# A change to a kernel

A Trainium2 kernel in raw Bass. Each change is traced through the code before it is run; then its result is given, and at the end why.

## The inputs

From the reference program:

~~~python
kernel_name = 'mk_adj_seq_d2_adj_r2_4c0839'
_drawn_inputs = setup_inputs
def setup_inputs(seed: int=0):
    np.random.seed(seed)
    _w = jnp.asarray
    def _rec_inputs():
        import jax
        import jax.numpy as jnp
        _gk = jax.random.key(seed)
        x = -0.0005207 + 1.001 * jax.random.normal(jax.random.fold_in(_gk, 1), (8, 2048, 128), jnp.float32)
        _a = jax.random.bernoulli(jax.random.fold_in(_gk, 2), 0.000976562, (8, 2048, 2048))
        _a = jnp.logical_or(_a, jnp.swapaxes(_a, -1, -2))
        _a = jnp.logical_or(_a, jnp.eye(2048, dtype=bool))
        _af = _a.astype(jnp.float32)
        _af = _af * jax.random.uniform(jax.random.fold_in(_gk, 3), (8, 2048, 2048), jnp.float32, 0.05, 1)
        adj = _af
        return (x, adj)
    x, adj = _rec_inputs()
    def _L0_gnn_setup():
        import jax, jax.numpy as jnp
        import numpy as np
        ALPHA = 0.2
        key = jax.random.key(seed)
        ks = jax.random.split(key, 6)
        B, N, F_IN, F_OUT = (4, 2048, 128, 128)
        return {'input': jax.random.normal(ks[0], (B, N, F_IN), dtype=jnp.float32), 'adj': jax.random.uniform(ks[1], (B, N, N), dtype=jnp.float32), 'W': jax.random.normal(ks[2], (F_IN, F_OUT), dtype=jnp.float32) * (np.sqrt(2.0) / np.sqrt(F_IN)), 'a1': jax.random.normal(ks[3], (F_OUT, 1), dtype=jnp.float32) * 0.1, 'a2': jax.random.normal(ks[4], (F_OUT, 1), dtype=jnp.float32) * 0.1, 'bias': jax.random.normal(ks[5], (N, F_OUT), dtype=jnp.float32) * 0.02}
    _L0_gnn_all = _L0_gnn_setup()
    _L0_gnn_in = {k: v for k, v in _L0_gnn_all.items() if k in ('W', 'a1', 'a2', 'bias')}
    del _L0_gnn_all
    def _L1_gnn_setup():
        import jax, jax.numpy as jnp
        import numpy as np
        BN_EPS = 1e-05
        key = jax.random.key(seed)
        k1, k2, k3, k4 = jax.random.split(key, 4)
        B, N, F = (4, 2048, 128)
        x = jax.random.normal(k1, (B, N, F), dtype=jnp.float32)
        adj = jax.random.uniform(k2, (B, N, N), dtype=jnp.float32)
        W = jax.random.normal(k3, (F, F), dtype=jnp.float32) * (1.0 / np.sqrt(F))
        b = jax.random.normal(k4, (F,), dtype=jnp.float32) * 0.01
        gamma = jnp.ones((F,), dtype=jnp.float32)
        beta = jnp.zeros((F,), dtype=jnp.float32)
        return {'x': x, 'adj': adj, 'W': W, 'b': b, 'gamma': gamma, 'beta': beta}
    _L1_gnn_all = _L1_gnn_setup()
    _L1_gnn_in = {k: v for k, v in _L1_gnn_all.items() if k in ('W', 'b', 'gamma', 'beta')}
    del _L1_gnn_all
    return {'x': x, 'adj': adj, 'L0_gnn_W': _L0_gnn_in['W'], 'L0_gnn_a1': _L0_gnn_in['a1'], 'L0_gnn_a2': _L0_gnn_in['a2'], 'L0_gnn_bias': _L0_gnn_in['bias'], 'L1_gnn_W': _L1_gnn_in['W'], 'L1_gnn_b': _L1_gnn_in['b'], 'L1_gnn_gamma': _L1_gnn_in['gamma'], 'L1_gnn_beta': _L1_gnn_in['beta']}
def setup_inputs(seed=0):
    import zlib
    import numpy as np
    out = dict(_drawn_inputs(seed))
    spreads = {'L1_gnn_gamma': (1.0, 0.2), 'L1_gnn_beta': (0.0, 0.1)}
    factors = {'L0_gnn_bias': 2.853, 'L1_gnn_b': 8.0}
    for name, (base, spread) in spreads.items():
        noise = np.random.default_rng([zlib.crc32(name.encode()), seed]).standard_normal(out[name].shape)
        drawn = base * np.exp(spread * noise) if base else spread * noise
        out[name] = jnp.asarray(drawn.astype(out[name].dtype))
    for name, factor in factors.items():
        out[name] = (out[name] * factor).astype(out[name].dtype)
    return out
~~~

## The kernel

This version passes the check below.

~~~python
from contextlib import ExitStack
import concourse.bass as bass
from concourse import mybir
F32 = mybir.dt.float32
F32R = mybir.dt.float32r
ALU = mybir.AluOpType
ACT = mybir.ActivationFunctionType
ALPHA = 0.2
BN_EPS = 1e-5
P = 128
FA1, FA2, FB2 = 2, 0, 1
SCRATCH = 1024
class Batch:
    def __init__(self, n, half, par):
        self.n, self.half, self.par = n, half, par
    def next(self):
        return Batch(self.n + 1, self.half if self.par == 0 else self.half + 1, 1 - self.par)
    def prev(self):
        return Batch(self.n - 1, self.half if self.par == 1 else self.half - 1, 1 - self.par)
def build(nc, adjT, xT, biasT, W, WT, a12, W1, b1, gamma, beta, outT):
    B, F, N = xT.shape
    NT = N // P
    CH = 512
    NC = N // CH
    TC = CH // P
    PRE = 2
    SLOTS = NT + PRE
    LEAD = 3
    ER = 4
    SPLIT = [1, 3, 5, 7, 9, 11, 13, 15]
    WHOLE = [t for t in range(NT) if t not in SPLIT]
    NS = NC * len(SPLIT)
    SIGMA = list(range(PRE, NT - 2)) + [1, NT - 2, NT - 1, 0]
    assert NT % ER == 0 and len(SPLIT) % 2 == 0 and NT - 1 in SPLIT and 0 in WHOLE
    assert F == P and B == 8 and NT == 16 and sorted(SIGMA) == list(range(NT))
    def slot_of(par, t):
        return NT + t if (par and t < PRE) else t
    X_STAGE = {0: slot_of(1, 0), 1: slot_of(1, 1), **{b: NT + 1 - b for b in range(2, B)}}
    STAGED = set(X_STAGE.values())
    with ExitStack() as ctx:
        def sb(name, shape, dt=F32):
            return ctx.enter_context(nc.sbuf_tensor(name, shape, dt))
        def sb_two_types(name, name_r, shape):
            place = -(-nc.sbuf_base // 32) * 32
            tensor = sb(name, shape)
            return tensor, nc.alloc_sbuf_tensor_at(name_r, shape, F32R, offset=place)
        def sem(name):
            return ctx.enter_context(nc.semaphore(name))
        f1_rows = nc.dram_tensor("f1_rows", [B, N], F32, kind="Internal").ap()
        xp_dram = nc.dram_tensor("xp_dram", [B, P, N], F32, kind="Internal").ap()
        y_dram = nc.dram_tensor("y_dram", [B, P, N], F32, kind="Internal").ap()
        slots = [sb(f"adj_slot{s}", [P, N]) for s in range(SLOTS)]
        scores, exp_lo = zip(*[sb_two_types(f"scores{e}", f"exp_lo{e}", [P, N]) for e in range(ER)])
        f1_all = [sb("f1_even", [P, N]), sb("f1_odd", [P, N])]
        region = [sb("region_even", [P, N]), sb("region_odd", [P, N])]
        exp_hi = [sb(f"exp_hi{c}", [P, CH], F32R) for c in range(NC)]
        hz, hz_lo = zip(*[sb_two_types(f"hz{e}", f"hz_lo{e}", [P, P]) for e in range(ER)])
        hz_hi = [sb(f"hz_hi{e}", [P, P], F32R) for e in range(2)]
        w_sb = sb("w_sb", [P, P])
        w1_sb = sb("w1_sb", [P, P])
        b1_sb = sb("b1_sb", [P, P])
        a12_sb = sb("a12_sb", [P, 2])
        wa_sb = sb("wa_sb", [P, 3])
        f12 = sb("f12", [P, B, NT, 2])
        mx = sb("mx", [P, ER])
        neg_mx = sb("neg_mx", [P, ER])
        zsum = sb("zsum", [P, ER])
        rz = sb("rz", [P, ER])
        stats = sb("stats", [P, B, NC, 6])
        mv = sb("mv", [P, 2])
        gb = sb("gb", [P, 2])
        eps = sb("eps", [P, 1])
        bn = sb("bn", [P, 4])
        wt_sb = scores[ER - 1][:, 0:P]
        ident = region[1][:, 0:P]
        f1_row = region[1][0:(B - 1) * NT, P:2 * P]
        wa1_cols = region[1][:, 2 * P:3 * P]
        fa1 = region[1][:, 3 * P:3 * P + (B - 1) * NT]
        acc0 = [ctx.enter_context(nc.psum_tensor(f"acc0_{c}", [P, CH], F32)) for c in range(NC)]
        acc1 = [ctx.enter_context(nc.psum_tensor(f"acc1_{c}", [P, CH], F32)) for c in range(NC)]
        slot_loaded = [sem(f"slot_loaded{s}") for s in range(SLOTS)]
        wt_loaded, w_loaded, w1_loaded = sem("wt_loaded"), sem("w_loaded"), sem("w1_loaded")
        a12_loaded, b1_loaded = sem("a12_loaded"), sem("b1_loaded")
        bias_loaded = [sem(f"bias_loaded{c}") for c in range(NC)]
        gb_loaded = sem("gb_loaded")
        f1_stored, f1_loaded = sem("f1_stored"), [sem("f1_loaded_even"), sem("f1_loaded_odd")]
        x_loaded = [sem(f"x_loaded{c}") for c in range(NC)]
        xp_stored = [sem(f"xp_stored{c}") for c in range(NC)]
        y_stored = [sem(f"y_stored{c}") for c in range(NC)]
        out_stored = sem("out_stored")
        wa_mm, f1_mm, f_mm, f_turned = sem("wa_mm"), sem("f1_mm"), sem("f_mm"), sem("f_turned")
        h_mm, sup_mm = sem("h_mm"), sem("sup_mm")
        whole_used = sem("whole_used")
        split_used = sem("split_used")
        l1_tile, l1_chunk = sem("l1_tile"), sem("l1_chunk")
        f1_out = sem("f1_out")
        hi_done, lo_done = sem("hi_done"), sem("lo_done")
        relu_out, neg_done, exp_done = sem("relu_out"), sem("neg_done"), sem("exp_done")
        h_out, y_out, sqrt_done, relu_done = sem("h_out"), sem("y_out"), sem("sqrt_done"), sem("relu_done")
        wa_out, f_out, row_out = sem("wa_out"), sem("f_out"), sem("row_out")
        leaky_done, score_begun = sem("leaky_done"), sem("score_begun")
        max_done, rz_done = sem("max_done"), sem("rz_done")
        xp_done, sup_out, stats_done = sem("xp_done"), sem("sup_out"), sem("stats_done")
        eps_set, mv_done, bn_done, sum_done = sem("eps_set"), sem("mv_done"), sem("bn_done"), sem("sum_done")
        hz_scaled = sem("hz_scaled")
        ident_set, hz_done, xb_done = sem("ident_set"), sem("hz_done"), sem("xb_done")
        def cols(c):
            return slice(c * CH, (c + 1) * CH)
        def tile_cols(t):
            return slice(t * P, (t + 1) * P)
        def adj_value(bt, t):
            if t == 0:
                return 16 * (bt.half + 1 + bt.par)
            if t < PRE:
                return 16 * (bt.n + 1)
            return 16 * (bt.n + 1 + (t in STAGED))
        def chunk_count(bt, t, c):
            return NS * bt.n + NC * SPLIT.index(t) + c + 1
        def wait_l0(eng, bt, t):
            if t in SPLIT:
                eng.wait_ge(split_used, chunk_count(bt, t, NC - 1))
            else:
                eng.wait_ge(whole_used, len(WHOLE) * bt.n + WHOLE.index(t) + 1)
        def wait_l1(eng, bt, k):
            if k == NT - 1:
                eng.wait_ge(l1_chunk, NC * (bt.n + 1))
            else:
                eng.wait_ge(l1_tile, (NT - 1) * bt.n + k + 1)
        def wait_ring(eng, bt, t):
            if t >= ER:
                wait_l0(eng, bt, t - ER)
            elif not is_first(bt):
                wait_l0(eng, bt.prev(), t - ER + NT)
        def is_first(bt):
            return isinstance(bt.n, int) and bt.n == 0
        def is_last(bt):
            return isinstance(bt.n, int) and bt.n == B - 1
        def steps(eng, step):
            step(Batch(0, 0, 0))
            with eng.Fori(0, (B - 2) // 2) as i:
                step(Batch(2 * i + 1, i, 1))
                step(Batch(2 * i + 2, i + 1, 0))
            step(Batch(B - 1, (B - 1) // 2, 1))
        loads = [(y_dram, b, "y") for b in range(B - 1)]
        order = [x for b in range(B - 1) for x in (("y", b), ("xp", b))] + [("xp", B - 1)]
        places = list(range(PRE)) + [slot_of(1, t) for t in SIGMA]
        home = dict(zip(order, places))
        earlier = {s: 0 for s in range(SLOTS)}
        for b in range(B):
            for t in range(NT):
                earlier[slot_of(b % 2, t)] += 1
        for s in STAGED:
            earlier[s] += 1
        for b in range(2, B):
            earlier[slot_of(b % 2, 1)] += 1
        block = ctx.enter_context(nc.Block())
        @block.sync
        def _(sp):
            def load_adj(bt, t):
                s = slot_of(bt.par, t)
                sp.dma_start(slots[s][:, :], adjT[bt.n, tile_cols(t), :]).then_inc(slot_loaded[s], 16)
            def load_x(b, s):
                sp.dma_start(slots[s][:, :], xT[b]).then_inc(slot_loaded[s], 16)
            def load_residual(bt, c):
                sp.wait_ge(hz_done, NT * bt.n + TC * (c + 1))
                sp.dma_start(region[bt.par][:, cols(c)], xT[bt.n][:, cols(c)]).then_inc(x_loaded[c], 16)
            def load_bias(bt):
                sp.wait_ge(leaky_done, NT * (bt.n + 1))
                for c in range(NC):
                    sp.dma_start(f1_all[bt.par][:, cols(c)], biasT[:, cols(c)]).then_inc(bias_loaded[c], 16)
            def store_xp(bt):
                for c in range(NC):
                    sp.wait_ge(xp_done, NC * bt.n + c + 1)
                    sp.dma_start(xp_dram[bt.n][:, cols(c)], region[bt.par][:, cols(c)]).then_inc(xp_stored[c], 16)
            def step(bt):
                nx = bt.next()
                if is_first(bt):
                    for k in range(NT):
                        if k + 1 >= NT:
                            continue
                        t = k + 1
                        if t > 2:
                            sp.wait_ge(relu_out, t - 1)
                        if t < B:
                            load_x(t, X_STAGE[t])
                        if t in STAGED:
                            sp.wait_ge(f_mm, NT + 1 - t + 1)
                        load_adj(bt, t)
                    sp.wait_ge(h_mm, NC)
                    load_adj(nx, 0)
                    for c in range(NC - 1):
                        load_residual(bt, c)
                    load_bias(bt)
                    load_residual(bt, NC - 1)
                else:
                    pv = bt.prev()
                    for k, t in enumerate(SIGMA):
                        wait_l1(sp, pv, k)
                        if t >= PRE:
                            load_adj(bt, t)
                        elif not is_last(bt):
                            if t == 1:
                                load_x(nx.n, slot_of(nx.par, 1))
                            else:
                                load_adj(nx, 0)
                        if k == 7:
                            load_residual(bt, 0)
                        if k == 11:
                            load_residual(bt, 1)
                        if k == 14:
                            load_residual(bt, 2)
                        if k == 14:
                            load_bias(bt)
                    load_residual(bt, 3)
                    for c in range(NC):
                        sp.wait_ge(y_out, NC * pv.n + c + 1)
                        sp.dma_start(y_dram[pv.n][:, cols(c)], region[pv.par][:, cols(c)]).then_inc(y_stored[c], 16)
                store_xp(bt)
                if not is_last(bt):
                    sp.wait_ge(h_mm, NC * (nx.n + 1))
                    load_adj(nx, 1)
            sp.dma_start(wt_sb[:, :], WT).then_inc(wt_loaded, 16)
            sp.dma_start(a12_sb[:, :], a12).then_inc(a12_loaded, 16)
            load_x(0, X_STAGE[0])
            sp.dma_start(w_sb[:, :], W).then_inc(w_loaded, 16)
            load_adj(Batch(0, 0, 0), 0)
            sp.dma_start(w1_sb[:, :], W1).then_inc(w1_loaded, 16)
            sp.dma_start(b1_sb[:, :], b1.partition_broadcast(P)).then_inc(b1_loaded, 16)
            sp.dma_start(gb[:, 0:1], gamma).then_inc(gb_loaded, 16)
            sp.dma_start(gb[:, 1:2], beta).then_inc(gb_loaded, 16)
            steps(sp, step)
            for c in range(NC):
                sp.wait_ge(y_stored[c], 16 * (B - 1))
                sp.wait_ge(xp_stored[c], 16 * B)
            for n, (what, b) in enumerate(order):
                if n >= PRE:
                    wait_l1(sp, Batch(B - 1, (B - 1) // 2, 1), n - PRE)
                s = home[what, b]
                src = y_dram if what == "y" else xp_dram
                sp.dma_start(slots[s][:, :], src[b]).then_inc(slot_loaded[s], 16)
            for b in [B - 1, *range(B - 1)]:
                n = 0 if b == B - 1 else b + 1
                sp.wait_ge(sum_done, n + 1)
                sp.dma_start(outT[b], slots[home["xp", b]][:, :]).then_inc(out_stored, 16)
            sp.wait_ge(out_stored, 16 * B)
        @block.tensor
        def _(pe):
            def f_columns(b):
                pe.wait_ge(slot_loaded[X_STAGE[b]], 16)
                if b > 0:
                    pe.wait_ge(f_out, b)
                for t in range(NT):
                    mm = pe.matmul(acc1[0][:, 3 * t:3 * t + 3], slots[X_STAGE[b]][:, tile_cols(t)], wa_sb[:, :],
                                   start=True, stop=True)
                mm.then_inc(f_mm, 1)
            def turn_f1():
                pe.wait_ge(f_out, B)
                pe.wait_ge(ident_set, 2)
                pe.transpose(acc1[1][0:(B - 1) * NT, 0:P], fa1, ident[:, :]).then_inc(f_turned, 1)
            def make_h(bt, x, banks, c):
                if not isinstance(bt.n, int) or bt.n >= 2:
                    pe.wait_ge(y_out, NC * (bt.n - 2) + c + 1)
                for q in range(TC):
                    mm = pe.matmul(banks[c][:, tile_cols(q)], x[:, tile_cols(TC * c + q)], w_sb[:, :],
                                   start=True, stop=True)
                mm.then_inc(h_mm, 1)
            def wait_acc0(bt, t, c):
                if t == 0 and is_first(bt):
                    pe.wait_ge(h_out, c + 1)
                elif t == 0:
                    pe.wait_ge(sup_out, NC * (bt.n - 1) + c + 1)
            def layer0(bt, t):
                e = t % ER
                pe.wait_ge(exp_done, NT * bt.n + t + 1)
                pe.wait_ge(hz_done, NT * bt.n + t + 1)
                for c in range(NC):
                    wait_acc0(bt, t, c)
                    mm = pe.matmul(acc0[c][:, :], hz[e][:, :], scores[e][:, cols(c)],
                                   start=(t == 0), stop=(t == NT - 1))
                    if t in SPLIT:
                        mm.then_inc(split_used, 1)
                if t in WHOLE:
                    mm.then_inc(whole_used, 1)
            def layer0_split(bt, t):
                e, m = t % ER, SPLIT.index(t)
                pe.wait_ge(hz_done, NT * bt.n + t + 1)
                for c in range(NC):
                    pe.wait_ge(lo_done, chunk_count(bt.prev(), t, c))
                    pe.matmul(acc0[c][:, :], hz_lo[e][:, :], exp_hi[c][:, :], start=False, stop=False)
                    pe.matmul(acc0[c][:, :], hz_hi[m % 2][:, :], exp_hi[c][:, :], start=False, stop=False)
                    pe.matmul(acc0[c][:, :], hz_hi[m % 2][:, :], exp_lo[e][:, cols(c)], start=False,
                              stop=(t == NT - 1)).then_inc(split_used, 1)
            def make_support(bt, c):
                pe.wait_ge(xp_done, NC * bt.n + c + 1)
                for q in range(TC):
                    mm = pe.matmul(acc0[c][:, tile_cols(q)], region[bt.par][:, tile_cols(TC * c + q)], w1_sb[:, :],
                                   start=True, stop=True)
                mm.then_inc(sup_mm, 1)
            def layer1(bt, k, last=False):
                t = SIGMA[k]
                if k == 0 or t % TC == 0:
                    pe.wait_ge(sup_out, NC * bt.n + t // TC + 1)
                for c in range(NC):
                    if k == 0 and not last:
                        pe.wait_ge(h_out, NC * (bt.n + 1) + c + 1)
                    elif k == 0:
                        pe.wait_ge(y_out, NC * (bt.n - 1) + c + 1)
                    mm = pe.matmul(acc1[c][:, :], region[bt.par][:, tile_cols(t)],
                                   slots[slot_of(bt.par, t)][:, cols(c)], start=(k == 0), stop=(k == NT - 1))
                    if k == NT - 1:
                        mm.then_inc(l1_chunk, 1)
                if k < NT - 1:
                    mm.then_inc(l1_tile, 1)
            def step(bt):
                nx = bt.next()
                ahead = 0
                for t in range(NT):
                    if is_first(bt):
                        if t + 1 < B:
                            f_columns(t + 1)
                    else:
                        while ahead < min(t + (LEAD if t > 0 else LEAD - 1), NT):
                            layer1(bt.prev(), ahead)
                            ahead += 1
                    if t in SPLIT and not is_first(bt):
                        layer0_split(bt, t)
                    else:
                        layer0(bt, t)
                    if is_first(bt) and t == B - 1:
                        turn_f1()
                if is_first(bt):
                    pe.wait_ge(row_out, 1)
                    pe.wait_ge(slot_loaded[X_STAGE[1]], 16)
                elif not is_last(bt):
                    pe.wait_ge(slot_loaded[slot_of(nx.par, 1)], 16 * nx.n)
                for c in range(NC):
                    if not is_last(bt):
                        make_h(nx, slots[slot_of(nx.par, 1)], acc1, c)
                    make_support(bt, c)
            pe.wait_ge(wt_loaded, 16)
            pe.wait_ge(a12_loaded, 16)
            pe.matmul(acc1[2][:, 0:2], wt_sb, a12_sb[:, :], start=True, stop=True).then_inc(wa_mm, 1)
            pe.wait_ge(slot_loaded[X_STAGE[0]], 16)
            pe.wait_ge(wa_out, 4)
            for c in range(NC):
                pe.matmul(acc0[c][:, :], wa1_cols, slots[X_STAGE[0]][:, cols(c)], start=True, stop=True)\
                    .then_inc(f1_mm, 1)
            f_columns(0)
            pe.wait_ge(w_loaded, 16)
            for c in range(NC):
                pe.wait_ge(f1_out, c + 1)
                make_h(Batch(0, 0, 0), slots[X_STAGE[0]], acc0, c)
            pe.wait_ge(w1_loaded, 16)
            steps(pe, step)
            for k in range(NT):
                layer1(Batch(B - 1, (B - 1) // 2, 1), k, last=True)
        @block.scalar
        def _(act):
            def store_f1():
                act.wait_ge(row_out, 1)
                act.dma_start(f1_rows[1:B].rearrange("b (t p) -> (b t) p", p=P), f1_row).then_inc(f1_stored, 16)
            def load_f1(bt):
                act.wait_ge(f1_stored, 16)
                if not (isinstance(bt.n, int) and bt.n < 2):
                    act.wait_ge(xb_done, NC * (bt.n - 1))
                act.dma_start(f1_all[bt.par][:, :], f1_rows[bt.n].partition_broadcast(P)).then_inc(f1_loaded[bt.par], 16)
            def positive_part(bt, t):
                if t == 0 and not is_first(bt):
                    act.wait_ge(f1_loaded[bt.par], 16 * (bt.half + bt.par))
                if t == 0 and is_first(bt):
                    act.wait_ge(f_out, 1)
                wait_ring(act, bt, t)
                act.activation(scores[t % ER][:, :], f1_all[bt.par][:, :], ACT.Relu, scale=(1 - ALPHA) / ALPHA,
                               bias=f12[:, bt.n, t, FB2:FB2 + 1]).then_inc(relu_out, 1)
            def exp(bt, t):
                e = t % ER
                act.wait_ge(max_done, NT * bt.n + t + 1)
                act.mul(neg_mx[:, e:e + 1], mx[:, e:e + 1], -1.0).then_inc(neg_done, 1)
                act.wait_ge(neg_done, NT * bt.n + t + 1)
                act.activation(scores[e][:, :], scores[e][:, :], ACT.Exp, bias=neg_mx[:, e:e + 1],
                               accum_out=zsum[:, e:e + 1]).then_inc(exp_done, 1)
            def exp_high(bt, t):
                e, m = t % ER, SPLIT.index(t)
                act.wait_ge(exp_done, NT * bt.n + t + 1)
                for c in range(NC):
                    act.wait_ge(split_used, NS * bt.n + NC * (m - 1) + c + 1)
                    act.copy(exp_hi[c][:, :], scores[e][:, cols(c)]).then_inc(hi_done, 1)
            def h_from_psum(bt, banks):
                for c in range(NC):
                    act.wait_ge(h_mm, NC * bt.n + c + 1)
                    if not isinstance(bt.n, int) or bt.n >= 2:
                        act.wait_ge(y_stored[c], 16 * (bt.n - 1))
                        act.wait_ge(stats_done, NC * (bt.n - 2) + c + 1)
                    elif bt.n == 1 and c == 0:
                        act.wait_ge(f1_stored, 16)
                    act.copy(region[bt.par][:, cols(c)], banks[c][:, :]).then_inc(h_out, 1)
            def y_from_psum(bt):
                wait_l1(act, bt, NT - 1)
                for c in range(NC):
                    act.copy(region[bt.par][:, cols(c)], acc1[c][:, :]).then_inc(y_out, 1)
            def step(bt):
                nx = bt.next()
                for t in range(NT):
                    exp(bt, t)
                    if t + 2 < NT:
                        positive_part(bt, t + 2)
                    elif t + 2 == NT and not is_last(bt):
                        positive_part(nx, 0)
                    if t in SPLIT and not is_first(bt):
                        exp_high(bt, t)
                    if is_first(bt) and t == B + 2:
                        store_f1()
                    if t == NT - 4 and not is_last(bt):
                        load_f1(nx)
                if not is_first(bt):
                    y_from_psum(bt.prev())
                if not is_last(bt):
                    positive_part(nx, 1)
                    h_from_psum(nx, acc1)
            first = Batch(0, 0, 0)
            for c in range(NC):
                act.wait_ge(f1_mm, c + 1)
                act.copy(f1_all[0][:, cols(c)], acc0[c][:, :]).then_inc(f1_out, 1)
            act.wait_ge(f1_out, NC)
            positive_part(first, 0)
            positive_part(first, 1)
            h_from_psum(first, acc0)
            steps(act, step)
            y_from_psum(Batch(B - 1, (B - 1) // 2, 1))
            act.wait_ge(mv_done, 1)
            act.wait_ge(eps_set, 1)
            act.activation(bn[:, 0:1], mv[:, 1:2], ACT.Sqrt, bias=eps[:, 0:1]).then_inc(sqrt_done, 1)
            act.wait_ge(bn_done, 4)
            for b in [B - 1, *range(B - 1)]:
                if b == B - 1:
                    y = region[b % 2]
                else:
                    s = home["y", b]
                    act.wait_ge(slot_loaded[s], 16 * (earlier[s] + 1))
                    y = slots[s]
                act.activation(y[:, :], y[:, :], ACT.Relu, scale=bn[:, 2:3], bias=bn[:, 3:4]).then_inc(relu_done, 1)
        @block.vector
        def _(dve):
            def f_from_psum(b):
                dve.wait_ge(f_mm, b + 1)
                f = acc1[0][:, 0:3 * NT].rearrange("p (t k) -> p t k", k=3)
                if b > 0:
                    dve.tensor_copy(fa1[:, (b - 1) * NT:b * NT], f[:, :, FA1])
                dve.tensor_copy(f12[:, b, :, :], f[:, :, 0:2]).then_inc(f_out, 1)
            def rows_from_psum():
                dve.wait_ge(f_turned, 1)
                dve.tensor_copy(f1_row, acc1[1][0:(B - 1) * NT, 0:P]).then_inc(row_out, 1)
            def leaky(bt, t):
                e = t % ER
                dve.wait_ge(relu_out, NT * bt.n + t + 1)
                dve.scalar_tensor_tensor(out=scores[e][:, :], in0=scores[e][:, :], scalar=f12[:, bt.n, t, FA2:FA2 + 1],
                                         in1=f1_all[bt.par][:, :], op0=ALU.add, op1=ALU.add).then_inc(leaky_done, 1)
            def score(bt, t):
                e, s = t % ER, slot_of(bt.par, t)
                dve.wait_ge(leaky_done, NT * bt.n + t + 1)
                dve.wait_ge(slot_loaded[s], adj_value(bt, t))
                dve.sem_inc(score_begun, 1)
                dve.tensor_tensor_reduce(scores[e][:, :], scores[e][:, :], slots[s][:, :], 1.0, NEG_BIG,
                                         ALU.mult, ALU.max, mx[:, e:e + 1]).then_inc(max_done, 1)
            def recip(bt, t):
                e = t % ER
                dve.wait_ge(exp_done, NT * bt.n + t + 1)
                wait_hz(bt, t)
                dve.reciprocal(rz[:, e:e + 1], zsum[:, e:e + 1]).then_inc(rz_done, 1)
            def wait_hz(bt, t):
                if not (is_first(bt) and t < ER):
                    dve.wait_ge(hz_done, NT * bt.n + t - ER + 1)
            def exp_low(bt, t):
                e, m = t % ER, SPLIT.index(t)
                for c in range(NC):
                    dve.wait_ge(hi_done, chunk_count(bt.prev(), t, c))
                    dve.tensor_tensor(exp_lo[e][:, cols(c)], scores[e][:, cols(c)], exp_hi[c][:, :].bitcast(F32),
                                      ALU.subtract).then_inc(lo_done, 1)
            def y_stats(bt):
                for c in range(NC):
                    dve.wait_ge(y_out, NC * bt.n + c + 1)
                    dve.bn_stats(stats[:, bt.n, c, :], region[bt.par][:, cols(c)]).then_inc(stats_done, 1)
            def make_xp(bt, c):
                dve.wait_ge(split_used, chunk_count(bt, NT - 1, c))
                dve.wait_ge(xb_done, NC * bt.n + c + 1)
                dve.tensor_tensor(region[bt.par][:, cols(c)], acc0[c][:, :], region[bt.par][:, cols(c)],
                                  ALU.add).then_inc(xp_done, 1)
            def support_from_psum(bt, c):
                dve.wait_ge(sup_mm, NC * bt.n + c + 1)
                dve.wait_ge(xp_stored[c], 16 * (bt.n + 1))
                dve.tensor_tensor(region[bt.par][:, cols(c)].rearrange("p (t f) -> p t f", f=P),
                                  acc0[c][:, :].rearrange("p (t f) -> p t f", f=P),
                                  b1_sb[:, :].unsqueeze(1).to_broadcast([P, TC, P]), ALU.add).then_inc(sup_out, 1)
            def step(bt):
                nx = bt.next()
                for t in range(NT):
                    if t > 0 or is_first(bt):
                        score(bt, t)
                    if t - 1 in SPLIT and not is_first(bt):
                        exp_low(bt, t - 1)
                    if t + 1 < NT:
                        leaky(bt, t + 1)
                    elif not is_last(bt):
                        leaky(nx, 0)
                    if t > 0 or is_first(bt):
                        recip(bt, t)
                    if is_first(bt) and 1 <= t < B:
                        f_from_psum(t)
                    if is_first(bt) and t == B + 1:
                        rows_from_psum()
                if not is_first(bt):
                    exp_low(bt, NT - 1)
                if not is_first(bt):
                    y_stats(bt.prev())
                for c in range(NC):
                    make_xp(bt, c)
                if not is_last(bt):
                    score(nx, 0)
                for c in range(NC):
                    support_from_psum(bt, c)
                if not is_last(bt):
                    recip(nx, 0)
            dve.memset(eps[:, :], BN_EPS).then_inc(eps_set, 1)
            dve.wait_ge(wa_mm, 1)
            dve.tensor_scalar(wa_sb[:, FA1:FA1 + 1], acc1[2][:, 0:1], ALPHA, None, ALU.mult).then_inc(wa_out, 1)
            dve.tensor_scalar(wa_sb[:, FA2:FA2 + 1], acc1[2][:, 1:2], ALPHA, None, ALU.mult).then_inc(wa_out, 1)
            dve.tensor_scalar(wa_sb[:, FB2:FB2 + 1], acc1[2][:, 1:2], 1 - ALPHA, None, ALU.mult).then_inc(wa_out, 1)
            dve.wait_ge(wa_out, 3)
            dve.tensor_copy(wa1_cols, wa_sb[:, FA1:FA1 + 1].to_broadcast([P, P])).then_inc(wa_out, 1)
            f_from_psum(0)
            dve.wait_ge(b1_loaded, 16)
            leaky(Batch(0, 0, 0), 0)
            steps(dve, step)
            y_stats(Batch(B - 1, (B - 1) // 2, 1))
            dve.wait_ge(stats_done, NC * B)
            dve.bn_aggr(mv[:, :], stats[:, :, :, :].rearrange("p b c s -> p (b c s)")).then_inc(mv_done, 1)
            dve.wait_ge(gb_loaded, 32)
            dve.wait_ge(sqrt_done, 1)
            dve.reciprocal(bn[:, 1:2], bn[:, 0:1]).then_inc(bn_done, 1)
            dve.wait_ge(bn_done, 1)
            dve.tensor_tensor(bn[:, 2:3], gb[:, 0:1], bn[:, 1:2], ALU.mult).then_inc(bn_done, 1)
            dve.wait_ge(bn_done, 2)
            dve.tensor_tensor(bn[:, 0:1], mv[:, 0:1], bn[:, 2:3], ALU.mult).then_inc(bn_done, 1)
            dve.wait_ge(bn_done, 3)
            dve.tensor_tensor(bn[:, 3:4], gb[:, 1:2], bn[:, 0:1], ALU.subtract).then_inc(bn_done, 1)
            for n, b in enumerate([B - 1, *range(B - 1)]):
                s = home["xp", b]
                y = region[b % 2] if b == B - 1 else slots[home["y", b]]
                dve.wait_ge(slot_loaded[s], 16 * (earlier[s] + 1))
                dve.wait_ge(relu_done, n + 1)
                dve.tensor_tensor(slots[s][:, :], slots[s][:, :], y[:, :], ALU.add).then_inc(sum_done, 1)
        @block.gpsimd
        def _(pool):
            def scale_h(bt, t):
                e = t % ER
                pool.wait_ge(rz_done, NT * bt.n + t + 1)
                if t % TC == 0:
                    pool.wait_ge(h_out, NC * bt.n + t // TC + 1)
                wait_ring(pool, bt, t)
                scaled = pool.tensor_tensor(hz[e][:, :], region[bt.par][:, tile_cols(t)],
                                            rz[:, e:e + 1].to_broadcast([P, P]), ALU.mult)
                if t in WHOLE or is_first(bt):
                    scaled.then_inc(hz_done, 1)
                    return
                scaled.then_inc(hz_scaled, 1)
                m = SPLIT.index(t)
                pool.wait_ge(split_used, NS * bt.n + NC * (m - 1))
                pool.tensor_tensor(hz_hi[m % 2][:, :], region[bt.par][:, tile_cols(t)],
                                   rz[:, e:e + 1].to_broadcast([P, P]), ALU.mult).then_inc(hz_scaled, 1)
                pool.wait_ge(hz_scaled, 2 * (len(SPLIT) * (bt.n - 1) + m + 1))
                pool.tensor_tensor(hz_lo[e][:, :], hz[e][:, :], hz_hi[m % 2][:, :].bitcast(F32),
                                   ALU.subtract).then_inc(hz_done, 1)
            def add_bias(bt, c):
                pool.wait_ge(x_loaded[c], 16 * (bt.n + 1))
                pool.wait_ge(bias_loaded[c], 16 * (bt.n + 1))
                pool.tensor_tensor(region[bt.par][:, cols(c)], region[bt.par][:, cols(c)],
                                   f1_all[bt.par][:, cols(c)], ALU.add).then_inc(xb_done, 1)
            def step(bt):
                for t in range(NT):
                    scale_h(bt, t)
                    if t == NT - 2 and not is_first(bt):
                        add_bias(bt, 0)
                        add_bias(bt, 1)
                for c in range(0 if is_first(bt) else 2, NC):
                    add_bias(bt, c)
            pool.memset(ident[:, :], 0.0).then_inc(ident_set, 1)
            pool.wait_ge(ident_set, 1)
            pool.affine_select(out=ident[:, :], in_=ident[:, :], compare_op=ALU.not_equal, fill=1.0,
                               base=0, pattern=[[-1, P]], channel_multiplier=1).then_inc(ident_set, 1)
            steps(pool, step)
NEG_BIG = -3.4028234663852886e38
def kernel(x, adj, L0_gnn_W, L0_gnn_a1, L0_gnn_a2, L0_gnn_bias, L1_gnn_W, L1_gnn_b, L1_gnn_gamma, L1_gnn_beta):
    import numpy as np
    import concourse.bacc as bacc
    from concourse.bass_utils import run_bass_kernel_spmd
    def lay(a):
        return np.ascontiguousarray(a)
    x, adj, W = np.asarray(x), np.asarray(adj), np.asarray(L0_gnn_W)
    arrays = {
        "adjT": lay(adj.transpose(0, 2, 1)),
        "xT": lay(x.transpose(0, 2, 1)),
        "biasT": lay(np.asarray(L0_gnn_bias).T),
        "W": lay(W),
        "WT": lay(W.T),
        "a12": lay(np.concatenate([np.asarray(L0_gnn_a1), np.asarray(L0_gnn_a2)], axis=1)),
        "W1": lay(L1_gnn_W),
        "b1": lay(L1_gnn_b),
        "gamma": lay(np.asarray(L1_gnn_gamma).reshape(-1, 1)),
        "beta": lay(np.asarray(L1_gnn_beta).reshape(-1, 1)),
    }
    nc = bacc.Bacc("TRN2", target_bir_lowering=False, num_devices=1, dynamic_dma_scratch_size=SCRATCH)
    args = [nc.dram_tensor(name, a.shape, F32, kind="ExternalInput").ap() for name, a in arrays.items()]
    out = nc.dram_tensor("outT", arrays["xT"].shape, F32, kind="ExternalOutput").ap()
    build(nc, *args, out)
    r = run_bass_kernel_spmd(nc, [arrays], core_ids=[0])
    return np.ascontiguousarray(np.asarray(r.results[0]["outT"]).transpose(0, 2, 1))
~~~

## The check

Each version is built for the chip and then run in the instruction-level simulator with its race detector on. The run must end, and the outputs must be finite and agree with the reference within bounds. A version can fail by a data race, a semaphore race, a deadlock, NaN or inf, wrong values, a read of memory that it has not written, or a refusal by the build. The simulator fills memory that was never written with NaN and refuses most reads of bytes that still belong to an earlier tile.

## Change 1, to the kernel above

~~~diff
--- before.py
+++ after.py
@@ -35,8 +35,10 @@
     assert F == P and B == 8 and NT == 16 and sorted(SIGMA) == list(range(NT))
     def slot_of(par, t):
         return NT + t if (par and t < PRE) else t
-    X_STAGE = {0: slot_of(1, 0), 1: slot_of(1, 1), **{b: NT + 1 - b for b in range(2, B)}}
-    STAGED = set(X_STAGE.values())
+    X_STAGE = {0: slot_of(1, 0), 1: slot_of(1, 1), **{b: NT - B + b for b in range(2, B)}}
+    STAGED = set(X_STAGE[b] for b in range(1, B))
+    F_STEP = {b: (3 * b - 1) // 2 for b in range(1, B)}
+    TURN_STEP = F_STEP[B - 1] + 1
     with ExitStack() as ctx:
         def sb(name, shape, dt=F32):
             return ctx.enter_context(nc.sbuf_tensor(name, shape, dt))
@@ -84,6 +86,7 @@
         bias_loaded = [sem(f"bias_loaded{c}") for c in range(NC)]
         gb_loaded = sem("gb_loaded")
         f1_stored, f1_loaded = sem("f1_stored"), [sem("f1_loaded_even"), sem("f1_loaded_odd")]
+        x0_loaded = [sem(f"x0_loaded{c}") for c in range(NC)]
         x_loaded = [sem(f"x_loaded{c}") for c in range(NC)]
         xp_stored = [sem(f"xp_stored{c}") for c in range(NC)]
         y_stored = [sem(f"y_stored{c}") for c in range(NC)]
@@ -110,7 +113,7 @@
             return slice(t * P, (t + 1) * P)
         def adj_value(bt, t):
             if t == 0:
-                return 16 * (bt.half + 1 + bt.par)
+                return 16 * (bt.half + 1)
             if t < PRE:
                 return 16 * (bt.n + 1)
             return 16 * (bt.n + 1 + (t in STAGED))
@@ -164,6 +167,10 @@
             def load_residual(bt, c):
                 sp.wait_ge(hz_done, NT * bt.n + TC * (c + 1))
                 sp.dma_start(region[bt.par][:, cols(c)], xT[bt.n][:, cols(c)]).then_inc(x_loaded[c], 16)
+            def load_f1(bt):
+                if not (isinstance(bt.n, int) and bt.n < 2):
+                    sp.wait_ge(xb_done, NC * (bt.n - 1))
+                sp.dma_start(f1_all[bt.par][:, :], f1_rows[bt.n].partition_broadcast(P)).then_inc(f1_loaded[bt.par], 16)
             def load_bias(bt):
                 sp.wait_ge(leaky_done, NT * (bt.n + 1))
                 for c in range(NC):
@@ -175,17 +182,17 @@
             def step(bt):
                 nx = bt.next()
                 if is_first(bt):
-                    for k in range(NT):
-                        if k + 1 >= NT:
-                            continue
-                        t = k + 1
-                        if t > 2:
-                            sp.wait_ge(relu_out, t - 1)
-                        if t < B:
-                            load_x(t, X_STAGE[t])
+                    for t in range(1, NT):
+                        for b in F_STEP:
+                            if F_STEP[b] == t - 1 or (t == 1 and F_STEP[b] == 0):
+                                load_x(b, X_STAGE[b])
                         if t in STAGED:
-                            sp.wait_ge(f_mm, NT + 1 - t + 1)
+                            sp.wait_ge(f_mm, t - (NT - B) + 2)
                         load_adj(bt, t)
+                    sp.wait_ge(row_out, 1)
+                    sp.dma_start(f1_rows[1:B].rearrange("b (t p) -> (b t) p", p=P), f1_row).then_inc(f1_stored, 16)
+                    sp.wait_ge(f1_stored, 16)
+                    load_f1(nx)
                     sp.wait_ge(h_mm, NC)
                     load_adj(nx, 0)
                     for c in range(NC - 1):
@@ -203,6 +210,8 @@
                                 load_x(nx.n, slot_of(nx.par, 1))
                             else:
                                 load_adj(nx, 0)
+                        if k == 11 and not is_last(bt):
+                            load_f1(nx)
                         if k == 7:
                             load_residual(bt, 0)
                         if k == 11:
@@ -221,7 +230,8 @@
                     load_adj(nx, 1)
             sp.dma_start(wt_sb[:, :], WT).then_inc(wt_loaded, 16)
             sp.dma_start(a12_sb[:, :], a12).then_inc(a12_loaded, 16)
-            load_x(0, X_STAGE[0])
+            for c in range(NC):
+                sp.dma_start(slots[X_STAGE[0]][:, cols(c)], xT[0][:, cols(c)]).then_inc(x0_loaded[c], 16)
             sp.dma_start(w_sb[:, :], W).then_inc(w_loaded, 16)
             load_adj(Batch(0, 0, 0), 0)
             sp.dma_start(w1_sb[:, :], W1).then_inc(w1_loaded, 16)
@@ -245,16 +255,16 @@
             sp.wait_ge(out_stored, 16 * B)
         @block.tensor
         def _(pe):
-            def f_columns(b):
-                pe.wait_ge(slot_loaded[X_STAGE[b]], 16)
+            def f_columns(b, tiles=range(NT), bank=acc1[0]):
                 if b > 0:
-                    pe.wait_ge(f_out, b)
-                for t in range(NT):
-                    mm = pe.matmul(acc1[0][:, 3 * t:3 * t + 3], slots[X_STAGE[b]][:, tile_cols(t)], wa_sb[:, :],
+                    pe.wait_ge(slot_loaded[X_STAGE[b]], 16)
+                    pe.wait_ge(f_out, b + 1)
+                for t in tiles:
+                    mm = pe.matmul(bank[:, 3 * t:3 * t + 3], slots[X_STAGE[b]][:, tile_cols(t)], wa_sb[:, :],
                                    start=True, stop=True)
                 mm.then_inc(f_mm, 1)
             def turn_f1():
-                pe.wait_ge(f_out, B)
+                pe.wait_ge(f_out, B + 1)
                 pe.wait_ge(ident_set, 2)
                 pe.transpose(acc1[1][0:(B - 1) * NT, 0:P], fa1, ident[:, :]).then_inc(f_turned, 1)
             def make_h(bt, x, banks, c):
@@ -316,8 +326,11 @@
                 ahead = 0
                 for t in range(NT):
                     if is_first(bt):
-                        if t + 1 < B:
-                            f_columns(t + 1)
+                        for b in F_STEP:
+                            if F_STEP[b] == t:
+                                f_columns(b)
+                        if t == TURN_STEP:
+                            turn_f1()
                     else:
                         while ahead < min(t + (LEAD if t > 0 else LEAD - 1), NT):
                             layer1(bt.prev(), ahead)
@@ -326,8 +339,6 @@
                         layer0_split(bt, t)
                     else:
                         layer0(bt, t)
-                    if is_first(bt) and t == B - 1:
-                        turn_f1()
                 if is_first(bt):
                     pe.wait_ge(row_out, 1)
                     pe.wait_ge(slot_loaded[X_STAGE[1]], 16)
@@ -340,12 +351,14 @@
             pe.wait_ge(wt_loaded, 16)
             pe.wait_ge(a12_loaded, 16)
             pe.matmul(acc1[2][:, 0:2], wt_sb, a12_sb[:, :], start=True, stop=True).then_inc(wa_mm, 1)
-            pe.wait_ge(slot_loaded[X_STAGE[0]], 16)
             pe.wait_ge(wa_out, 4)
             for c in range(NC):
+                pe.wait_ge(x0_loaded[c], 16)
+                if c == 0:
+                    f_columns(0, [0], acc1[3])
                 pe.matmul(acc0[c][:, :], wa1_cols, slots[X_STAGE[0]][:, cols(c)], start=True, stop=True)\
                     .then_inc(f1_mm, 1)
-            f_columns(0)
+            f_columns(0, range(1, NT))
             pe.wait_ge(w_loaded, 16)
             for c in range(NC):
                 pe.wait_ge(f1_out, c + 1)
@@ -356,19 +369,13 @@
                 layer1(Batch(B - 1, (B - 1) // 2, 1), k, last=True)
         @block.scalar
         def _(act):
-            def store_f1():
-                act.wait_ge(row_out, 1)
-                act.dma_start(f1_rows[1:B].rearrange("b (t p) -> (b t) p", p=P), f1_row).then_inc(f1_stored, 16)
-            def load_f1(bt):
-                act.wait_ge(f1_stored, 16)
-                if not (isinstance(bt.n, int) and bt.n < 2):
-                    act.wait_ge(xb_done, NC * (bt.n - 1))
-                act.dma_start(f1_all[bt.par][:, :], f1_rows[bt.n].partition_broadcast(P)).then_inc(f1_loaded[bt.par], 16)
             def positive_part(bt, t):
                 if t == 0 and not is_first(bt):
                     act.wait_ge(f1_loaded[bt.par], 16 * (bt.half + bt.par))
                 if t == 0 and is_first(bt):
                     act.wait_ge(f_out, 1)
+                if t == 1 and is_first(bt):
+                    act.wait_ge(f_out, 2)
                 wait_ring(act, bt, t)
                 act.activation(scores[t % ER][:, :], f1_all[bt.par][:, :], ACT.Relu, scale=(1 - ALPHA) / ALPHA,
                                bias=f12[:, bt.n, t, FB2:FB2 + 1]).then_inc(relu_out, 1)
@@ -404,14 +411,10 @@
                     exp(bt, t)
                     if t + 2 < NT:
                         positive_part(bt, t + 2)
-                    elif t + 2 == NT and not is_last(bt):
+                    elif t + (1 if is_first(bt) else 2) == NT and not is_last(bt):
                         positive_part(nx, 0)
                     if t in SPLIT and not is_first(bt):
                         exp_high(bt, t)
-                    if is_first(bt) and t == B + 2:
-                        store_f1()
-                    if t == NT - 4 and not is_last(bt):
-                        load_f1(nx)
                 if not is_first(bt):
                     y_from_psum(bt.prev())
                 if not is_last(bt):
@@ -442,11 +445,12 @@
         @block.vector
         def _(dve):
             def f_from_psum(b):
-                dve.wait_ge(f_mm, b + 1)
+                dve.wait_ge(f_mm, b + 2)
                 f = acc1[0][:, 0:3 * NT].rearrange("p (t k) -> p t k", k=3)
                 if b > 0:
                     dve.tensor_copy(fa1[:, (b - 1) * NT:b * NT], f[:, :, FA1])
-                dve.tensor_copy(f12[:, b, :, :], f[:, :, 0:2]).then_inc(f_out, 1)
+                tiles = slice(0 if b else 1, NT)
+                dve.tensor_copy(f12[:, b, tiles, :], f[:, tiles, 0:2]).then_inc(f_out, 1)
             def rows_from_psum():
                 dve.wait_ge(f_turned, 1)
                 dve.tensor_copy(f1_row, acc1[1][0:(B - 1) * NT, 0:P]).then_inc(row_out, 1)
@@ -504,10 +508,12 @@
                         leaky(nx, 0)
                     if t > 0 or is_first(bt):
                         recip(bt, t)
-                    if is_first(bt) and 1 <= t < B:
-                        f_from_psum(t)
-                    if is_first(bt) and t == B + 1:
-                        rows_from_psum()
+                    if is_first(bt):
+                        for b in F_STEP:
+                            if F_STEP[b] + 1 == t:
+                                f_from_psum(b)
+                        if t == TURN_STEP + 1:
+                            rows_from_psum()
                 if not is_first(bt):
                     exp_low(bt, NT - 1)
                 if not is_first(bt):
@@ -527,6 +533,8 @@
             dve.tensor_scalar(wa_sb[:, FB2:FB2 + 1], acc1[2][:, 1:2], 1 - ALPHA, None, ALU.mult).then_inc(wa_out, 1)
             dve.wait_ge(wa_out, 3)
             dve.tensor_copy(wa1_cols, wa_sb[:, FA1:FA1 + 1].to_broadcast([P, P])).then_inc(wa_out, 1)
+            dve.wait_ge(f_mm, 1)
+            dve.tensor_copy(f12[:, 0, 0, :], acc1[3][:, 0:2]).then_inc(f_out, 1)
             f_from_psum(0)
             dve.wait_ge(b1_loaded, 16)
             leaky(Batch(0, 0, 0), 0)
~~~

### Trace

1. Hunks in order.
- `X_STAGE` b=2..7 becomes slots 10..15 ascending. `STAGED` drops slot 16. New `F_STEP`, `TURN_STEP`.
- Four new `x0_loaded` semaphores. `adj_value(t==0)` loses `bt.par`.
- sync: `load_f1` arrives. The first step loses its `relu_out` waits, loads x by `F_STEP`, and stores the f1 rows. Later steps load f1 at k=11. x0 comes in four chunks.
- tensor: `f_columns` gets tiles and bank, with tile 0 of batch 0 going to `acc1[3]`. `turn_f1` moves to `TURN_STEP`.
- scalar: loses both DMA helpers, gains a `f_out` 2 wait, and moves `positive_part(nx, 0)` in the first step.
- vector: f copies shift, with a separate tile-0 copy.

2. Constants. `(3*b-1)//2` gives b=1..7 → 1,2,4,5,7,8,10, so `TURN_STEP` is 11. `X_STAGE` is {0:16, 1:17, 2:10, ..., 7:15} and `STAGED` is {17,10..15}.

3. Do slot counts still agree? x0 no longer increments `slot_loaded[16]`, so slot 16 sees only adj tile 0 of batches 1,3,5,7: values 16,32,48,64. `16 * (bt.half + 1)` with half 0,1,2,3 matches. Slot 0 with par 0 is unchanged. Slots 10..15 get x once, so 16*(n+2) holds. Slot 17 sees x1, adj1, x3, adj3, and so on: batch 1 tile 1 waits for 32, which matches. At the end `earlier[16]`=4, `earlier[17]`=4+1+3=8 and `earlier[10]`=9, all equal to the real loads.

4. Sync's first step. x1 goes out at t=2, x2 at 3, x3 at 5, x4 at 6, x5 at 8, x6 at 9, x7 at 11. The other arm, `F_STEP[b] == 0`, never holds. Could an adj load overwrite an x still being read? `sp.wait_ge(f_mm, t - (NT - B) + 2)` is 4 at t=10 and 9 at t=15. `f_mm` counts 1 (tile 0), 2 (rest of batch 0), then b+2 after batch b. Slot 10 holds x2, done at 4; slot 15 holds x7, done at 9. Exact.

5. The lost `relu_out` waits: what did they guard? In the first step each adj slot is written for the first time, or after a staged x covered in step 4. Slot 16 is rewritten only after `sp.wait_ge(h_mm, NC)`, and slot 17 after `h_mm` 8; PE reads of x0 and x1 precede those increments, and matmuls complete in order. The waits were pacing only.

6. x0 chunks. PE waits `x0_loaded[c]` before each f1 matmul. `f_columns(0, [0], acc1[3])` reads columns 0:128, inside chunk 0. The remaining tiles come after all four waits, as does `make_h`. One semaphore per DMA leaves no shared count.

7. Batch 0's f12. PE writes `acc1[3][:, 0:3]`; vector waits `f_mm` 1 and copies `[:, 0:2]` into `f12[:, 0, 0, :]`, both [P,2]. The other tiles land in `acc1[0]` columns 3:48, and vector reads tiles 1..15 after `f_mm` 2, so the unwritten columns 0:3 are skipped. For b>0 all 16 tiles are written before the read. While vector reads `acc1[3]`, PE writes `acc0` and `acc1[0]`, other banks. The next write to `acc1[3]` is `make_h` of batch 1, behind `row_out`. Scalar reads tile 0 after `f_out` 1 and tile 1 after `f_out` 2; later tiles follow on the same queue. `leaky` goes through `relu_out`, so the vector engine's own write of f12 is also behind a semaphore.

8. `f_columns(b)` waits `f_out` b+1: total increments are 1+8=9. b=1 needs 2 (batch 0 complete), b=7 needs 8 (batch 6 copied), `turn_f1` needs 9. So `acc1[0]` is never rewritten under a reader.

9. Deadlock through that wait? Vector copies b at the end of its step `F_STEP[b]+1`, after `score`, `leaky` of the following tile, and `recip`.
- PE step 2 (b=2) needs vector step 2: `leaky(3)` has no ring wait, and `recip(2)` needs exp 2 only.
- PE step 5 (b=4) needs vector step 5: `leaky(6)` needs layer0(2), finished; `recip(5)` needs hz of tile 1.
- PE step 8 (b=6) needs vector step 8: `leaky(9)` needs layer0(5), and adj 8 is already issued.
- PE step 10 (b=7) needs vector step 9.
- PE step 11 needs vector step 11: `leaky(12)` needs layer0(8), and `score(11)` needs adj 11, issued once `f_mm` reaches 5 (b=3, PE step 4).

x7 is issued at sync t=11 before that wait. Vector step 12 then waits `f_turned`, signalled ahead of layer0(11). No cycle.

10. Row store on sync. It follows `row_out` 1, from vector step 12. Before that sync waits up to `f_mm` 9 (PE step 10), so adj 15 is already issued and no later score starves. `f1_stored` is waited in full before `load_f1(nx)` reads DRAM. The scratch in `region[1]` (ident, fa1, f1_row, wa1_cols) is overwritten by `h_from_psum` of batch 1, which still has `act.wait_ge(f1_stored, 16)`; the transpose and f1 matmuls lie behind that chain.

11. Scalar's moved relu. At t=14 neither arm fires; at t=15, 15+1==NT, so `positive_part(nx, 0)` follows `exp(15)`. Vector at t=15 runs `score(15)` first, then `leaky(nx, 0)` needing `relu_out` 17. `exp(15)` needs only `score(15)`. The relu needs layer0(12) and `f1_loaded` odd 16, both reachable without `recip(15)`. Relu order stays 17 then 18, and later batches keep t=14.

12. `load_f1` at k=11 for batches 2..7. Bytes of `f1_all[nx.par]` were last read by `add_bias` of the previous batch; the wait is `xb_done` ≥ NC*(nx.n-1)=NC*bt.n, covering batches 0..n-1. Earlier relu, leaky and bias DMA of that buffer are all upstream of `xb_done`. The `f1_stored` wait dropped from these trips was already passed by sync in its first step. k=11 needs layer1(pv,11), issued at PE step 9 of bt, while scalar wants f1 at t=14, so nothing circles. Counts: n=2 needs 16*1, n=3 16*2, n=7 16*4; the odd buffer receives loads for 1,3,5,7. Agreement.

13. `make_h(1)` on `acc1` waits `row_out` 1, behind every vector read of `acc1[0]` and `acc1[1]`. Semaphores total about 86 of the 256 on the core, of which some are reserved. Operand types and compute engines are unchanged; the f1 store and loads are plain DMAs, and the Trainium skill allows SP for those.

14. Weighing: the riskiest new access is the split f12 and `acc1[3]` path, closed by `dve.wait_ge(f_mm, 1)` and `act.wait_ge(f_out, 2)`. Next is sync's f1 reload, closed by `sp.wait_ge(xb_done, NC * (bt.n - 1))`. No fault was found; the forecast is a pass, with residual risk in an overlooked wait cycle.

Verdict before the run: it passes the check (chance of passing: 90 in 100).

### Result

The version passed the check.

## Why change 1 passed

A near version failed with a data race:

~~~text
PsumBankConflict: PSUM bank conflict (core 0): PE WRITE(acc1_0) and the earlier DVE READ(acc1_0) both use PSUM bank 4, partitions 0-31, and nothing orders them: the earlier instruction is DVE instruction #6 and engine PE is only synchronized with DVE instructions through #5.
Prior Instruction I-3377 : DVE TensorCopy wait:S[f_mm]>=1 out=[dt.float32@f12_set:[[256, 128], [1, 2]]] in=[dt.float32@acc1_0_set:[[512, 128], [1, 2]]]  update:S[f_out]++1
[cut]
~~~

From that version to this one:

~~~diff
--- before.py
+++ after.py
@@ -256,10 +256,10 @@
         @block.tensor
         def _(pe):
-            def f_columns(b, tiles=range(NT)):
+            def f_columns(b, tiles=range(NT), bank=acc1[0]):
                 if b > 0:
                     pe.wait_ge(slot_loaded[X_STAGE[b]], 16)
                     pe.wait_ge(f_out, b + 1)
                 for t in tiles:
-                    mm = pe.matmul(acc1[0][:, 3 * t:3 * t + 3], slots[X_STAGE[b]][:, tile_cols(t)], wa_sb[:, :],
+                    mm = pe.matmul(bank[:, 3 * t:3 * t + 3], slots[X_STAGE[b]][:, tile_cols(t)], wa_sb[:, :],
                                    start=True, stop=True)
                 mm.then_inc(f_mm, 1)
@@ -356,5 +356,5 @@
                 pe.wait_ge(x0_loaded[c], 16)
                 if c == 0:
-                    f_columns(0, [0])
+                    f_columns(0, [0], acc1[3])
                 pe.matmul(acc0[c][:, :], wa1_cols, slots[X_STAGE[0]][:, cols(c)], start=True, stop=True)\
                     .then_inc(f1_mm, 1)
@@ -535,5 +535,5 @@
             dve.tensor_copy(wa1_cols, wa_sb[:, FA1:FA1 + 1].to_broadcast([P, P])).then_inc(wa_out, 1)
             dve.wait_ge(f_mm, 1)
-            dve.tensor_copy(f12[:, 0, 0, :], acc1[0][:, 0:2]).then_inc(f_out, 1)
+            dve.tensor_copy(f12[:, 0, 0, :], acc1[3][:, 0:2]).then_inc(f_out, 1)
             f_from_psum(0)
             dve.wait_ge(b1_loaded, 16)
~~~

Tile 0's pair moves out of PSUM early, and PE goes straight on. Between `f_columns(0, [0], acc1[3])` and `f_columns(0, range(1, NT))` PE waits only on `x0_loaded[c]`, never on the vector engine; the `f_out` wait sits under `if b > 0`. So PE writes columns 3:48 of `acc1[0]` while vector may still be copying tile 0. The bank argument keeps this right: `dve.tensor_copy(f12[:, 0, 0, :], acc1[3][:, 0:2])` reads another bank. The next writer of `acc1[3]` is `make_h` of batch 1, behind `row_out`.

In the near version tile 0 lay in `acc1[0]`. The message names DVE's copy that waits `f_mm` 1, and says PE is ordered only through DVE #5. That is the `wa1_cols` copy, the fifth DVE instruction, reached by `pe.wait_ge(wa_out, 4)`; the f12 copy is #6. The PE write is one of the matmuls of tiles 1 to 15, likely the first: the printed part of the message names its tensor and bank but not the instruction, and every later PE write of `acc1[0]` waits on `f_out` or `row_out`. The columns are disjoint, but the rule, in the message and in the Trainium skill's PSUM page, goes by bank and 32-partition quadrant. That page reports the collision for disjoint columns on trn2; this kernel's near version was not run there.

The trace in hindsight. The forecast was right. Step 7 decided it: it placed the vector read in `acc1[3]` while PE writes `acc0` and `acc1[0]`, and found `row_out` ahead of the next writer. Step 8 kept later `f_columns` off a bank under a reader, with 1+8=9 `f_out` increments. Recounts agree: `F_STEP` 1,2,4,5,7,8,10; `f_mm` 4 at t=10 and 9 at t=15; slot 17 has 8 loads before the closing ones; 86 semaphores. The pass settles for the simulator the wait cycles doubted in steps 9 to 12 and left as residual risk in step 14. No step rested on a left-out line.

To carry over. When a change lets a reader start after part of a group of matmuls, check whether TensorE's next writes use the same PSUM bank and quadrants; disjoint columns alone are not enough, and a separate bank or a semaphore keeps them apart.
